# Four graph layers with residuals and layer norms over 32 graphs

A Trainium2 kernel in Tile, and a series of changes to it. Each change is traced through the code, then its result is given.

For each of 32 graphs with 512 nodes and 256 features, the kernel runs a neighbour-sum layer, a four-head additive attention, an eight-head attention weighted by the adjacency and a final attention layer, each with a residual and a layer norm. TensorE writes its matmuls and transposes into eight PSUM banks: two slots of two banks in `ps_s` and two slots of one bank each in `ps_t` and `ps_m`. ScalarE and VectorE empty those banks, ScalarE computes the exponentials, and GpSimd adds rows and the second layer's residual in SBUF. SBUF tiles of one tag share a fixed number of slots: a tile takes a slot at its first write, and the slot is free again once every access of the earlier tile has run. The order between engines follows from the tracked reads and writes of each tile and from these slot releases.

## The inputs

The reference program's inputs, by name, type and shape:

~~~text
x: float32 [32, 512, 256]
adj: float32 [32, 512, 512]
nodemask: int32 [32, 512]
L0_gnn_eps: float32 [1]
L0_gnn_W1: float32 [256, 512]
L0_gnn_b1: float32 [512]
L0_gnn_W2: float32 [512, 256]
L0_gnn_b2: float32 [256]
L1_gnn_W: float32 [256, 4, 64]
L1_gnn_a_src: float32 [4, 64]
L1_gnn_a_dst: float32 [4, 64]
L1_gnn_bias: float32 [256]
L2_gnn_Wq: float32 [256, 256]
L2_gnn_Wk: float32 [256, 256]
L2_gnn_Wv: float32 [256, 256]
L2_gnn_Wo: float32 [256, 256]
L2_gnn_bo: float32 [256]
L3_gnn_W: float32 [256, 256]
~~~

## The kernel

This version passes the check below.

~~~python
import math
from contextlib import ExitStack
import concourse.bass as bass
import concourse.tile as tile
from concourse import mybir
from concourse.masks import make_identity
from concourse._compat import with_exitstack
F32 = mybir.dt.float32
I32 = mybir.dt.int32
AF = mybir.ActivationFunctionType
ALU = mybir.AluOpType
AX = mybir.AxisListType
P = 128
NEG = -1e30
SLOPE = 0.2
LN_EPS = 1e-5
ADJ_EPS = 1e-6
EDGE = 0.5
H1 = 4
H2 = 8
def row_bcast(ap, n):
    return bass.AP(tensor=ap.tensor, offset=ap.offset, ap=[[0, P], [1, n]])
@with_exitstack
def four_layer_graph_kernel(
    ctx: ExitStack,
    tc: tile.TileContext,
    x: bass.AP,
    adj: bass.AP,
    nodemask: bass.AP,
    eps0: bass.AP,
    w1: bass.AP,
    b1: bass.AP,
    w2: bass.AP,
    b2: bass.AP,
    wg: bass.AP,
    a_src: bass.AP,
    a_dst: bass.AP,
    gbias: bass.AP,
    wq: bass.AP,
    wk: bass.AP,
    wv: bass.AP,
    wo: bass.AP,
    bo: bass.AP,
    w3: bass.AP,
    out: bass.AP,
):
    nc = tc.nc
    B, N, D = x.shape
    NC = N // P
    DC = D // P
    DH = w1.shape[1]
    HC = DH // P
    F1 = D // H1
    F2 = D // H2
    QSCALE = 1.0 / math.sqrt(F2)
    const = ctx.enter_context(tc.tile_pool(name="const", bufs=1))
    big = ctx.enter_context(tc.tile_pool(name="big", bufs=2))
    wide = ctx.enter_context(tc.tile_pool(name="wide", bufs=5))
    mid = ctx.enter_context(tc.tile_pool(name="mid", bufs=2))
    small = ctx.enter_context(tc.tile_pool(name="small", bufs=4))
    ps_s = ctx.enter_context(tc.tile_pool(name="ps_s", bufs=2, space=bass.MemoryType.PSUM))
    ps_t = ctx.enter_context(tc.tile_pool(name="ps_t", bufs=2, space=bass.MemoryType.PSUM))
    ps_m = ctx.enter_context(tc.tile_pool(name="ps_m", bufs=2, space=bass.MemoryType.PSUM))
    def t_bank(name):
        return ps_t.tile([P, N], F32, tag="t", name=name)
    def m_bank(shape, name):
        return ps_m.tile(shape, F32, tag="m", name=name)
    def s_banks(name):
        return ps_s.tile([P, 2, N], F32, tag="s", name=name)
    ident = const.tile([P, P], F32, name="ident")
    make_identity(nc, ident)
    nhalf = const.tile([P, NC], F32, name="nhalf")
    nc.gpsimd.memset(nhalf, -0.5)
    ones = const.tile([P, NC * H2], F32, name="ones")
    nc.gpsimd.memset(ones, 1.0)
    w1_sb = const.tile([P, DC, DH], F32, name="w1_sb")
    nc.scalar.dma_start(w1_sb, w1.rearrange("(c p) f -> p c f", p=P))
    w2_sb = const.tile([P, HC, D], F32, name="w2_sb")
    nc.scalar.dma_start(w2_sb, w2.rearrange("(c p) f -> p c f", p=P))
    b1_sb = const.tile([P, HC], F32, name="b1_sb")
    nc.scalar.dma_start(b1_sb, b1.rearrange("(c p) -> p c", p=P))
    wg_sb = const.tile([P, DC, D], F32, name="wg_sb")
    nc.scalar.dma_start(wg_sb, wg.rearrange("(c p) h f -> p c (h f)", p=P))
    w3_sb = const.tile([P, DC, D], F32, name="w3_sb")
    nc.scalar.dma_start(w3_sb, w3.rearrange("(c p) f -> p c f", p=P))
    b2_bc = const.tile([P, D], F32, name="b2_bc")
    nc.scalar.dma_start(b2_bc, row_bcast(b2, D))
    gb_bc = const.tile([P, D], F32, name="gb_bc")
    nc.scalar.dma_start(gb_bc, row_bcast(gbias, D))
    bo_bc = const.tile([P, D], F32, name="bo_bc")
    nc.scalar.dma_start(bo_bc, row_bcast(bo, D))
    eps_bc = const.tile([P, 1], F32, name="eps_bc")
    nc.scalar.dma_start(eps_bc, row_bcast(eps0, 1))
    eps1 = const.tile([P, 1], F32, name="eps1")
    nc.vector.tensor_scalar_add(eps1, eps_bc, 1.0)
    selfw = const.tile([P, P], F32, name="selfw")
    nc.vector.tensor_scalar_mul(selfw, ident, eps1)
    wa = {}
    for name, a in (("src", a_src), ("dst", a_dst)):
        a_bc = mid.tile([P, D], F32, tag="y", name=f"a_{name}")
        nc.scalar.dma_start(a_bc, row_bcast(a, D))
        prod = mid.tile([P, DC, D], F32, tag="y", name=f"wa_{name}_prod")
        for c in range(DC):
            nc.vector.tensor_mul(prod[:, c, :], wg_sb[:, c, :], a_bc)
        wa[name] = const.tile([P, DC, H1], F32, name=f"wa_{name}")
        nc.vector.tensor_reduce(
            wa[name], prod.rearrange("p c (h f) -> p c h f", h=H1), AX.X, ALU.add
        )
    wsrc_bc = const.tile([P, DC, H1, P], F32, name="wsrc_bc")
    for c in range(DC):
        nc.vector.tensor_copy(
            wsrc_bc[:, c, :, :], wa["src"][:, c, :, None].to_broadcast([P, H1, P])
        )
    wT = {}
    for name, w in (("q", wq), ("k", wk), ("v", wv), ("o", wo)):
        raw = mid.tile([P, DC, D], F32, tag="y", name=f"w{name}_raw")
        nc.scalar.dma_start(raw, w.rearrange("(c p) f -> p c f", p=P))
        wT[name] = const.tile([P, DC, D], F32, name=f"w{name}T")
        pt = t_bank(f"w{name}_t")
        for ci in range(DC):
            for co in range(DC):
                nc.tensor.transpose(
                    pt[:, ci * D + co * P : ci * D + (co + 1) * P],
                    raw[:, co, ci * P : (ci + 1) * P],
                    ident,
                )
        nc.scalar.copy(wT[name].rearrange("p c f -> p (c f)"), pt)
    def blk(i):
        return slice(i * P, (i + 1) * P)
    def features_first(t, g, name):
        r = mid.tile([P, DC, N], F32, tag="xT", name=f"{name}_{g}")
        for d in range(DC):
            pt = t_bank(f"{name}_t_{g}_{d}")
            for c in range(NC):
                nc.tensor.transpose(pt[:, blk(c)], t[:, c, blk(d)], ident)
            nc.scalar.copy(r[:, d, :], pt)
        return r
    def add_row(t, row, g, name):
        r = mid.tile([P, NC, D], F32, tag="xb", name=f"{name}_{g}")
        nc.gpsimd.tensor_add(r, t, row[:, None, :].to_broadcast([P, NC, D]))
        return r
    def layernorm(r, g, name):
        st = small.tile([P, NC, 6], F32, tag="st", name=f"{name}_st_{g}")
        mv = small.tile([P, NC, 2], F32, tag="mv", name=f"{name}_mv_{g}")
        for c in range(NC):
            nc.vector.bn_stats(st[:, c, :], r[:, c, :])
            nc.vector.bn_aggr(mv[:, c, :], st[:, c, :])
        ve = small.tile([P, NC], F32, tag="ve", name=f"{name}_ve_{g}")
        nc.vector.tensor_scalar_add(ve, mv[:, :, 1], LN_EPS)
        rstd = small.tile([P, NC], F32, tag="rstd", name=f"{name}_rstd_{g}")
        nc.gpsimd.tensor_tensor(rstd, ve, nhalf, ALU.pow)
        y = mid.tile([P, NC, D], F32, tag="xcur", name=f"{name}_{g}", bufs=3)
        for c in range(NC):
            nc.vector.tensor_scalar(
                y[:, c, :], r[:, c, :], mv[:, c, 0:1], rstd[:, c : c + 1],
                op0=ALU.subtract, op1=ALU.mult,
            )
        return y
    def project(xT, w, g, name, heads, f):
        v = mid.tile([P, NC, heads, f + 1], F32, tag="aug", name=f"{name}_{g}")
        nc.gpsimd.tensor_copy(
            v[:, :, :, f], ones[:, : NC * heads].rearrange("p (c h) -> p c h", c=NC)
        )
        for c2 in range(NC // 2):
            pv = m_bank([P, 2, D], f"{name}_ps_{g}_{c2}")
            for j in range(2):
                for d in range(DC):
                    nc.tensor.matmul(
                        pv[:, j, :], xT[:, d, blk(2 * c2 + j)], w[:, d, :],
                        start=(d == 0), stop=(d == DC - 1),
                    )
            for j in range(2):
                nc.scalar.copy(
                    v[:, 2 * c2 + j, :, :f], pv[:, j, :].rearrange("p (h f) -> p h f", h=heads)
                )
        return v
    def transposed(e, g, name, weight=None):
        r = big.tile([P, NC, N], F32, tag="pT", name=f"{name}_{g}")
        for jc in range(NC):
            pt = t_bank(f"{name}_t_{g}_{jc}")
            for c in range(NC):
                nc.tensor.transpose(pt[:, blk(c)], e[:, c, blk(jc)], ident)
            if weight is None:
                nc.scalar.copy(r[:, jc, :], pt)
            else:
                nc.vector.scalar_tensor_tensor(
                    r[:, jc, :], weight[:, jc, :], ADJ_EPS, pt, op0=ALU.add, op1=ALU.mult
                )
        return r
    def attend(eT, v, h, f, y, g, name):
        po = m_bank([P, NC, f + 1], f"{name}_ps_{g}")
        for c in range(NC):
            for jc in range(NC):
                nc.tensor.matmul(
                    po[:, c, :], eT[:, jc, blk(c)], v[:, jc, h, :],
                    start=(jc == 0), stop=(jc == NC - 1),
                )
        rd = small.tile([P, NC, 1], F32, tag="rd", name=f"{name}_rd_{g}")
        nc.vector.reciprocal(rd, po[:, :, f : f + 1])
        nc.vector.tensor_mul(y[:, :, h, :], po[:, :, :f], rd.to_broadcast([P, NC, f]))
    for g in range(B):
        xg = mid.tile([P, NC, D], F32, tag="xin", name=f"x_{g}")
        nc.sync.dma_start(xg, x[g].rearrange("(c p) d -> p c d", p=P))
        A = big.tile([P, NC, N], F32, tag="A", name=f"A_{g}")
        nc.sync.dma_start(A, adj[g].rearrange("(c p) m -> p c m", p=P))
        nm_i = mid.tile([P, N], I32, tag="nmi", name=f"nm_i_{g}")
        nc.sync.dma_start(nm_i, row_bcast(nodemask[g], N))
        AT = big.tile([P, NC, N], F32, tag="AT", name=f"AT_{g}")
        for m in range(NC):
            pt = t_bank(f"AT_t_{g}_{m}")
            for c in range(NC):
                nc.tensor.transpose(pt[:, blk(c)], A[:, c, blk(m)], ident)
            nc.scalar.copy(AT[:, m, :], pt)
        noedge = big.tile([P, NC, N], F32, tag="noedge", name=f"noedge_{g}", bufs=1)
        nc.vector.tensor_scalar(noedge, A, EDGE, NEG, op0=ALU.is_le, op1=ALU.mult)
        nonode = mid.tile([P, N], F32, tag="nonode", name=f"nonode_{g}")
        nc.vector.tensor_scalar(nonode, nm_i, 0.0, NEG, op0=ALU.is_equal, op1=ALU.mult)
        xb = add_row(xg, b2_bc, g, "xb0")
        hT = mid.tile([P, DC, N], F32, tag="r", name=f"hT_{g}", bufs=3)
        for d in range(DC):
            ph = m_bank([P, N], f"hT_ps_{g}_{d}")
            for m in range(NC):
                nc.tensor.matmul(ph, xg[:, m, blk(d)], AT[:, m, :], start=(m == 0), stop=False)
            for m in range(NC):
                nc.tensor.matmul(
                    ph[:, blk(m)], xg[:, m, blk(d)], selfw, start=False, stop=(m == NC - 1)
                )
            nc.scalar.copy(hT[:, d, :], ph)
        h1T = wide.tile([P, HC, N], F32, tag="wide", name=f"h1T_{g}")
        for f in range(HC):
            ph = m_bank([P, N], f"h1T_ps_{g}_{f}")
            for d in range(DC):
                nc.tensor.matmul(
                    ph, w1_sb[:, d, blk(f)], hT[:, d, :], start=(d == 0), stop=(d == DC - 1)
                )
            nc.scalar.activation(h1T[:, f, :], ph, AF.Relu, bias=b1_sb[:, f : f + 1])
        r = mid.tile([P, NC, D], F32, tag="r", name=f"r0_{g}", bufs=3)
        for c2 in range(NC // 2):
            py = m_bank([P, 2, D], f"y0_ps_{g}_{c2}")
            for j in range(2):
                for f in range(HC):
                    nc.tensor.matmul(
                        py[:, j, :], h1T[:, f, blk(2 * c2 + j)], w2_sb[:, f, :],
                        start=(f == 0), stop=(f == HC - 1),
                    )
            nc.vector.tensor_add(r[:, 2 * c2 : 2 * c2 + 2, :], py, xb[:, 2 * c2 : 2 * c2 + 2, :])
        xc = layernorm(r, g, "x1")
        xT = features_first(xc, g, "xT1")
        xb = add_row(xc, gb_bc, g, "xb1")
        v = project(xT, wg_sb, g, "h1", H1, F1)
        pe = m_bank([P, NC, H1], f"edst_ps_{g}")
        for c in range(NC):
            for d in range(DC):
                nc.tensor.matmul(
                    pe[:, c, :], xT[:, d, blk(c)], wa["dst"][:, d, :],
                    start=(d == 0), stop=(d == DC - 1),
                )
        edst = small.tile([P, NC, H1], F32, tag="edst", name=f"edst_{g}")
        nc.scalar.copy(edst, pe)
        y = mid.tile([P, NC, H1, F1], F32, tag="y", name=f"y1_{g}")
        for hp in range(H1 // 2):
            ps = s_banks(f"esrc_{g}_{hp}")
            for j in range(2):
                for d in range(DC):
                    nc.tensor.matmul(
                        ps[:, j, :], wsrc_bc[:, d, 2 * hp + j, :], xT[:, d, :],
                        start=(d == 0), stop=(d == DC - 1),
                    )
            for j in range(2):
                h = 2 * hp + j
                z = wide.tile([P, NC, N], F32, tag="wide", name=f"z1_{g}_{h}")
                for c in range(NC):
                    nc.vector.scalar_tensor_tensor(
                        z[:, c, :], ps[:, j, :], edst[:, c, h : h + 1], noedge[:, c, :],
                        op0=ALU.add, op1=ALU.add,
                    )
                nc.vector.scalar_tensor_tensor(z, z, SLOPE, z, op0=ALU.mult, op1=ALU.max)
                nmax = small.tile([P, NC], F32, tag="nmax", name=f"nmax1_{g}_{h}")
                nc.vector.tensor_reduce(nmax, z, AX.X, ALU.max, negate=True)
                for c in range(NC):
                    nc.scalar.activation(
                        z[:, c, :], z[:, c, :], AF.Exp, bias=nmax[:, c : c + 1]
                    )
                eT = transposed(z, f"{g}_{h}", "eT1")
                attend(eT, v, h, F1, y, f"{g}_{h}", "o1")
        r = mid.tile([P, NC, D], F32, tag="r", name=f"r1_{g}", bufs=3)
        nc.gpsimd.tensor_add(r, y.rearrange("p c h f -> p c (h f)"), xb)
        xc = layernorm(r, g, "x2")
        xT = features_first(xc, g, "xT2")
        xb = add_row(xc, bo_bc, g, "xb2")
        qkT = {}
        for name in ("q", "k"):
            qkT[name] = mid.tile([P, DC, N], F32, tag=f"{name}T", name=f"{name}T_{g}", bufs=1)
            for o in range(DC):
                pq = m_bank([P, N], f"{name}T_ps_{g}_{o}")
                for d in range(DC):
                    nc.tensor.matmul(
                        pq, wT[name][:, d, blk(o)], xT[:, d, :],
                        start=(d == 0), stop=(d == DC - 1),
                    )
                nc.scalar.copy(qkT[name][:, o, :], pq)
        v = project(xT, wT["v"], g, "v2", H2, F2)
        y = mid.tile([P, NC, H2, F2], F32, tag="y", name=f"y2_{g}")
        for hp in range(H2 // 2):
            e = [
                wide.tile([P, NC, N], F32, tag="wide", name=f"e2_{g}_{2 * hp + j}")
                for j in range(2)
            ]
            for c in range(NC):
                ps = s_banks(f"s2_{g}_{hp}_{c}")
                for j in range(2):
                    o, p0 = divmod((2 * hp + j) * F2, P)
                    nc.tensor.matmul(
                        ps[:, j, :],
                        qkT["q"][p0 : p0 + F2, o, blk(c)],
                        qkT["k"][p0 : p0 + F2, o, :],
                        start=True, stop=True,
                    )
                nmax = small.tile([P, 2], F32, tag="nmax", name=f"nmax2_{g}_{hp}_{c}")
                nc.vector.tensor_reduce(nmax, ps, AX.X, ALU.max, negate=True)
                nms = small.tile([P, 2], F32, tag="nms", name=f"nms2_{g}_{hp}_{c}")
                nc.vector.tensor_scalar_mul(nms, nmax, QSCALE)
                for j in range(2):
                    nc.scalar.activation(
                        e[j][:, c, :], ps[:, j, :], AF.Exp, bias=nms[:, j : j + 1], scale=QSCALE
                    )
            for j in range(2):
                h = 2 * hp + j
                eT = transposed(e[j], f"{g}_{h}", "eT2", weight=AT)
                attend(eT, v, h, F2, y, f"{g}_{h}", "o2")
        yT = features_first(y.rearrange("p c h f -> p c (h f)"), g, "yT2")
        r = mid.tile([P, NC, D], F32, tag="r", name=f"r2_{g}", bufs=3)
        for c2 in range(NC // 2):
            py = m_bank([P, 2, D], f"o2p_ps_{g}_{c2}")
            for j in range(2):
                for d in range(DC):
                    nc.tensor.matmul(
                        py[:, j, :], yT[:, d, blk(2 * c2 + j)], wT["o"][:, d, :],
                        start=(d == 0), stop=(d == DC - 1),
                    )
            nc.vector.tensor_add(r[:, 2 * c2 : 2 * c2 + 2, :], py, xb[:, 2 * c2 : 2 * c2 + 2, :])
        xc = layernorm(r, g, "x3")
        xT = features_first(xc, g, "xT3")
        iT = mid.tile([P, DC, N], F32, tag="r", name=f"iT_{g}", bufs=3)
        for o in range(DC):
            pq = m_bank([P, N], f"iT_ps_{g}_{o}")
            for d in range(DC):
                nc.tensor.matmul(
                    pq, w3_sb[:, d, blk(o)], xT[:, d, :], start=(d == 0), stop=(d == DC - 1)
                )
            nc.scalar.copy(iT[:, o, :], pq)
        z = wide.tile([P, NC, N], F32, tag="wide", name=f"z3_{g}")
        for c2 in range(NC // 2):
            ps = s_banks(f"s3_{g}_{c2}")
            for j in range(2):
                for d in range(DC):
                    nc.tensor.matmul(
                        ps[:, j, :], iT[:, d, blk(2 * c2 + j)], xT[:, d, :],
                        start=(d == 0), stop=(d == DC - 1),
                    )
            cs = slice(2 * c2, 2 * c2 + 2)
            nc.vector.tensor_mul(z[:, cs, :], ps, A[:, cs, :])
            nc.gpsimd.tensor_add(z[:, cs, :], z[:, cs, :], nonode[:, None, :].to_broadcast([P, 2, N]))
        nmax = small.tile([P, NC], F32, tag="nmax", name=f"nmax3_{g}")
        nc.vector.tensor_reduce(nmax, z, AX.X, ALU.max, negate=True)
        den = small.tile([P, NC], F32, tag="den", name=f"den3_{g}")
        for c in range(NC):
            nc.scalar.activation(
                z[:, c, :], z[:, c, :], AF.Exp, bias=nmax[:, c : c + 1],
                accum_out=den[:, c : c + 1],
            )
        rd = small.tile([P, NC], F32, tag="rd3", name=f"rd3_{g}")
        nc.vector.reciprocal(rd, den)
        eT = transposed(z, g, "eT3")
        r = mid.tile([P, NC, D], F32, tag="r", name=f"r3_{g}", bufs=3)
        for c2 in range(NC // 2):
            py = m_bank([P, 2, D], f"o3_ps_{g}_{c2}")
            for j in range(2):
                for t in range(NC):
                    nc.tensor.matmul(
                        py[:, j, :], eT[:, t, blk(2 * c2 + j)], xc[:, t, :],
                        start=(t == 0), stop=(t == NC - 1),
                    )
            for j in range(2):
                c = 2 * c2 + j
                nc.vector.scalar_tensor_tensor(
                    r[:, c, :], py[:, j, :], rd[:, c : c + 1], xc[:, c, :],
                    op0=ALU.mult, op1=ALU.add,
                )
        xc = layernorm(r, g, "x4")
        nc.sync.dma_start(out[g].rearrange("(c p) d -> p c d", p=P), xc)
_INS = [
    "x", "adj", "nodemask",
    "L0_gnn_eps", "L0_gnn_W1", "L0_gnn_b1", "L0_gnn_W2", "L0_gnn_b2",
    "L1_gnn_W", "L1_gnn_a_src", "L1_gnn_a_dst", "L1_gnn_bias",
    "L2_gnn_Wq", "L2_gnn_Wk", "L2_gnn_Wv", "L2_gnn_Wo", "L2_gnn_bo",
    "L3_gnn_W",
]
_OUTS = [((32, 512, 256), "float32")]
def kernel(**inputs):
    import numpy as _np
    import concourse.bacc as _bacc
    import concourse.tile as _tile
    from concourse import mybir as _mybir
    from concourse.bass_utils import run_bass_kernel_spmd as _run
    nc = _bacc.Bacc("TRN2", target_bir_lowering=False, num_devices=1)
    arrays, args = {}, []
    for name in _INS:
        a = _np.ascontiguousarray(inputs[name])
        arrays[f"in_{name}_dram"] = a
        args.append(nc.dram_tensor(f"in_{name}_dram", a.shape, _mybir.dt.from_np(a.dtype), kind="ExternalInput").ap())
    for i, (shape, dtype) in enumerate(_OUTS):
        dt = _mybir.dt.from_np(_np.dtype(dtype))
        args.append(nc.dram_tensor(f"out_{i}_dram", shape, dt, kind="ExternalOutput").ap())
    with _tile.TileContext(nc) as tc:
        four_layer_graph_kernel(tc, *args)
    r = _run(nc, [arrays], core_ids=[0])
    got = tuple(r.results[0][f"out_{i}_dram"] for i in range(len(_OUTS)))
    return got[0]
~~~

## The check

Each version is built for the chip and then run in the instruction-level simulator with its race detector on. The run must end, and the outputs must be finite and agree with the reference within bounds. A version can fail by a data race (a PSUM bank conflict among them), a semaphore race, a deadlock, NaN or inf, wrong values, a read of memory that it has not written, or a refusal by the build. The simulator fills memory that was never written with NaN and refuses most reads of bytes that still belong to an earlier tile. Tile gives a tile its slot at its first write; tiles of one tag take their slots in the order in which the code first writes them, while other ready work may be reordered; a deadlock over slots is found when the kernel is built.

## Change 1, to the kernel above

~~~diff
--- before.py
+++ after.py
@@ -97,9 +97,9 @@
     nc.vector.tensor_scalar_mul(selfw, ident, eps1)
     wa = {}
     for name, a in (("src", a_src), ("dst", a_dst)):
-        a_bc = mid.tile([P, D], F32, tag="y", name=f"a_{name}")
+        a_bc = mid.tile([P, D], F32, tag="mid", name=f"a_{name}")
         nc.scalar.dma_start(a_bc, row_bcast(a, D))
-        prod = mid.tile([P, DC, D], F32, tag="y", name=f"wa_{name}_prod")
+        prod = mid.tile([P, DC, D], F32, tag="mid", name=f"wa_{name}_prod")
         for c in range(DC):
             nc.vector.tensor_mul(prod[:, c, :], wg_sb[:, c, :], a_bc)
         wa[name] = const.tile([P, DC, H1], F32, name=f"wa_{name}")
@@ -113,7 +113,7 @@
         )
     wT = {}
     for name, w in (("q", wq), ("k", wk), ("v", wv), ("o", wo)):
-        raw = mid.tile([P, DC, D], F32, tag="y", name=f"w{name}_raw")
+        raw = mid.tile([P, DC, D], F32, tag="mid", name=f"w{name}_raw")
         nc.scalar.dma_start(raw, w.rearrange("(c p) f -> p c f", p=P))
         wT[name] = const.tile([P, DC, D], F32, name=f"w{name}T")
         pt = t_bank(f"w{name}_t")
@@ -128,7 +128,7 @@
     def blk(i):
         return slice(i * P, (i + 1) * P)
     def features_first(t, g, name):
-        r = mid.tile([P, DC, N], F32, tag="xT", name=f"{name}_{g}")
+        r = mid.tile([P, DC, N], F32, tag="mid", name=f"{name}_{g}")
         for d in range(DC):
             pt = t_bank(f"{name}_t_{g}_{d}")
             for c in range(NC):
@@ -136,7 +136,7 @@
             nc.scalar.copy(r[:, d, :], pt)
         return r
     def add_row(t, row, g, name):
-        r = mid.tile([P, NC, D], F32, tag="xb", name=f"{name}_{g}")
+        r = mid.tile([P, NC, D], F32, tag="mid", name=f"{name}_{g}")
         nc.gpsimd.tensor_add(r, t, row[:, None, :].to_broadcast([P, NC, D]))
         return r
     def layernorm(r, g, name):
@@ -216,7 +216,7 @@
         nonode = mid.tile([P, N], F32, tag="nonode", name=f"nonode_{g}")
         nc.vector.tensor_scalar(nonode, nm_i, 0.0, NEG, op0=ALU.is_equal, op1=ALU.mult)
         xb = add_row(xg, b2_bc, g, "xb0")
-        hT = mid.tile([P, DC, N], F32, tag="r", name=f"hT_{g}", bufs=3)
+        hT = mid.tile([P, DC, N], F32, tag="mid", name=f"hT_{g}")
         for d in range(DC):
             ph = m_bank([P, N], f"hT_ps_{g}_{d}")
             for m in range(NC):
@@ -234,7 +234,7 @@
                     ph, w1_sb[:, d, blk(f)], hT[:, d, :], start=(d == 0), stop=(d == DC - 1)
                 )
             nc.scalar.activation(h1T[:, f, :], ph, AF.Relu, bias=b1_sb[:, f : f + 1])
-        r = mid.tile([P, NC, D], F32, tag="r", name=f"r0_{g}", bufs=3)
+        r = mid.tile([P, NC, D], F32, tag="mid", name=f"r0_{g}")
         for c2 in range(NC // 2):
             py = m_bank([P, 2, D], f"y0_ps_{g}_{c2}")
             for j in range(2):
@@ -300,7 +300,7 @@
                     )
                 nc.scalar.copy(qkT[name][:, o, :], pq)
         v = project(xT, wT["v"], g, "v2", H2, F2)
-        y = mid.tile([P, NC, H2, F2], F32, tag="y", name=f"y2_{g}")
+        y = mid.tile([P, NC, H2, F2], F32, tag="mid", name=f"y2_{g}")
         for hp in range(H2 // 2):
             e = [
                 wide.tile([P, NC, N], F32, tag="wide", name=f"e2_{g}_{2 * hp + j}")
@@ -329,7 +329,7 @@
                 eT = transposed(e[j], f"{g}_{h}", "eT2", weight=AT)
                 attend(eT, v, h, F2, y, f"{g}_{h}", "o2")
         yT = features_first(y.rearrange("p c h f -> p c (h f)"), g, "yT2")
-        r = mid.tile([P, NC, D], F32, tag="r", name=f"r2_{g}", bufs=3)
+        r = mid.tile([P, NC, D], F32, tag="mid", name=f"r2_{g}")
         for c2 in range(NC // 2):
             py = m_bank([P, 2, D], f"o2p_ps_{g}_{c2}")
             for j in range(2):
@@ -341,7 +341,7 @@
             nc.vector.tensor_add(r[:, 2 * c2 : 2 * c2 + 2, :], py, xb[:, 2 * c2 : 2 * c2 + 2, :])
         xc = layernorm(r, g, "x3")
         xT = features_first(xc, g, "xT3")
-        iT = mid.tile([P, DC, N], F32, tag="r", name=f"iT_{g}", bufs=3)
+        iT = mid.tile([P, DC, N], F32, tag="mid", name=f"iT_{g}")
         for o in range(DC):
             pq = m_bank([P, N], f"iT_ps_{g}_{o}")
             for d in range(DC):
@@ -372,7 +372,7 @@
         rd = small.tile([P, NC], F32, tag="rd3", name=f"rd3_{g}")
         nc.vector.reciprocal(rd, den)
         eT = transposed(z, g, "eT3")
-        r = mid.tile([P, NC, D], F32, tag="r", name=f"r3_{g}", bufs=3)
+        r = mid.tile([P, NC, D], F32, tag="mid", name=f"r3_{g}")
         for c2 in range(NC // 2):
             py = m_bank([P, 2, D], f"o3_ps_{g}_{c2}")
             for j in range(2):
~~~

Setup tiles, `features_first` and `add_row` results, `hT`, `r0`, `y2`, `r2`, `iT` and `r3` move to one tag, `mid`, with the pool's two slots. Two things are to be checked: whether a `mid` slot can be free for `r0` given the remaining reads of `xb0` and `hT`, and whether one can be free for `yT2` given the remaining reads of `y2` and `xb2`.

`xb0` and `hT` take the two `mid` slots. The first write of `r0` is the `nc.vector.tensor_add` at `c2` = 0, which leaves half of `xb0` unread. Its `py` sums over all `HC` blocks of `h1T`, and each block came from matmuls over both halves of `hT`. Every read of `hT` thus precedes that write, and `r0` takes its slot.

`y2` gets the slot of `xT2`, since its first write needs `v` and, by the order of the banks of tag `m`, comes after every `q`, `k` and `v` matmul that reads `xT2`. `xb2` and `y2` then hold both slots when `yT2` is due. `xb2` is read by the adds into `r2`, which need `yT2`, so only `y2` can give way. Eight transposes read `y2`, four into each of two `pt` banks. The first write of `yT2` is `nc.scalar.copy(r[:, d, :], pt)` at `d` = 0. `ps_t` has two slots, and the last `attend` needed every earlier bank emptied, so the transposes for `d` = 1 can run before that copy. `y2` is then fully read and `yT2` takes its slot. For `r2`, the two `py` tiles fit the two `ps_m` slots, so all reads of `yT2` can end before the first add.

Verdict: it passes the check.

Result: the version passed the check.

## Change 2, on top of change 1

~~~diff
--- before.py
+++ after.py
@@ -97,9 +97,9 @@
     nc.vector.tensor_scalar_mul(selfw, ident, eps1)
     wa = {}
     for name, a in (("src", a_src), ("dst", a_dst)):
-        a_bc = mid.tile([P, D], F32, tag="mid", name=f"a_{name}")
+        a_bc = mid.tile([P, D], F32, tag="y", name=f"a_{name}")
         nc.scalar.dma_start(a_bc, row_bcast(a, D))
-        prod = mid.tile([P, DC, D], F32, tag="mid", name=f"wa_{name}_prod")
+        prod = mid.tile([P, DC, D], F32, tag="y", name=f"wa_{name}_prod")
         for c in range(DC):
             nc.vector.tensor_mul(prod[:, c, :], wg_sb[:, c, :], a_bc)
         wa[name] = const.tile([P, DC, H1], F32, name=f"wa_{name}")
@@ -128,7 +128,7 @@
     def blk(i):
         return slice(i * P, (i + 1) * P)
     def features_first(t, g, name):
-        r = mid.tile([P, DC, N], F32, tag="mid", name=f"{name}_{g}")
+        r = mid.tile([P, DC, N], F32, tag="xT", name=f"{name}_{g}")
         for d in range(DC):
             pt = t_bank(f"{name}_t_{g}_{d}")
             for c in range(NC):
@@ -136,7 +136,7 @@
             nc.scalar.copy(r[:, d, :], pt)
         return r
     def add_row(t, row, g, name):
-        r = mid.tile([P, NC, D], F32, tag="mid", name=f"{name}_{g}")
+        r = mid.tile([P, NC, D], F32, tag="xb", name=f"{name}_{g}")
         nc.gpsimd.tensor_add(r, t, row[:, None, :].to_broadcast([P, NC, D]))
         return r
     def layernorm(r, g, name):
@@ -257,7 +257,7 @@
                 )
         edst = small.tile([P, NC, H1], F32, tag="edst", name=f"edst_{g}")
         nc.scalar.copy(edst, pe)
-        y = mid.tile([P, NC, H1, F1], F32, tag="y", name=f"y1_{g}")
+        y = mid.tile([P, NC, H1, F1], F32, tag="mid", name=f"y1_{g}")
         for hp in range(H1 // 2):
             ps = s_banks(f"esrc_{g}_{hp}")
             for j in range(2):
@@ -283,7 +283,7 @@
                     )
                 eT = transposed(z, f"{g}_{h}", "eT1")
                 attend(eT, v, h, F1, y, f"{g}_{h}", "o1")
-        r = mid.tile([P, NC, D], F32, tag="r", name=f"r1_{g}", bufs=3)
+        r = mid.tile([P, NC, D], F32, tag="mid", name=f"r1_{g}")
         nc.gpsimd.tensor_add(r, y.rearrange("p c h f -> p c (h f)"), xb)
         xc = layernorm(r, g, "x2")
         xT = features_first(xc, g, "xT2")
~~~

The `a_bc` and `prod` tiles return to tag `y`, `features_first` to `xT` and `add_row` to `xb`, while `y1` and `r1` join the two-slot tag `mid`. Two things are to be checked: whether `r1` can take a `mid` slot while `y1` is still to be read, and whether `yT2` and then `r2` can get slots given the remaining reads of `y2` and `xb2`.

`y1` is first written by the `attend` of head 0. That head depends on `xT1`, the transposed layer norm of `r0`, so `hT` and `r0` have been read in full and both `mid` slots can be empty. `y1` takes one. `nc.gpsimd.tensor_add(r, y.rearrange("p c h f -> p c (h f)"), xb)` reads `y1` and `xb1`, and `xb1` lies in tag `xb`. The other `mid` slot is therefore free for `r1`.

`y2` follows from `xT2`, hence from the layer norm of `r1`, so it finds both slots empty and holds one. `yT2` belongs to tag `xT`: `xT1` was consumed before `r1`, so one of its two slots is free whatever still reads `y2`. `r2` takes the second `mid` slot, and `xb2`, which its adds read, sits in tag `xb`. `iT` needs `xT3`, made from `r2`, so both slots are empty again for `iT` and `r3`. The tags `mid`, `y`, `xT` and `xb` take 8, 4, 8 and 8 KiB, equal to the 8, 8 and 12 of `mid`, `y` and `r` in the version it starts from.

Verdict: it passes the check.

Result: the version passed the check.

## Change 3, on top of change 1

~~~diff
--- before.py
+++ after.py
@@ -329,7 +329,7 @@
                 eT = transposed(e[j], f"{g}_{h}", "eT2", weight=AT)
                 attend(eT, v, h, F2, y, f"{g}_{h}", "o2")
         yT = features_first(y.rearrange("p c h f -> p c (h f)"), g, "yT2")
-        r = mid.tile([P, NC, D], F32, tag="mid", name=f"r2_{g}")
+        r = mid.tile([P, NC, D], F32, tag="r", name=f"r2_{g}", bufs=3)
         for c2 in range(NC // 2):
             py = m_bank([P, 2, D], f"o2p_ps_{g}_{c2}")
             for j in range(2):
~~~

The tile `r2` moves from the two-slot tag `mid` to the tag `r` with `bufs=3`, which `r1` also uses, and every other tile keeps its tag. Two things are to be checked: whether `r2` can get an `r` slot alongside `r1`, and whether a `mid` slot can be free for the first write of `yT2` given the remaining reads of `y2` and `xb2`.

Tag `r` holds `r1` and `r2` only, and it has three slots of 4 KiB. `r1` is written before `r2` in each graph, and its last reads are in the layer norm "x2". Even while `r1` is held, two `r` slots remain for `r2`. No byte is added: `r1` already gave `r` its three slots, and `y2` keeps each `mid` slot at 4 KiB.

`xb2` and `y2` hold both `mid` slots before `yT2`. The adds into `r2` are the only readers of `xb2`, and their `py` needs `yT2`, so `xb2` stays. `y2` is read by four transposes for `d` = 0 and four for `d` = 1, each group into its own `pt`. `ps_t` has two slots, both emptied once the last `attend` has its `eT`, so both groups can finish before `nc.scalar.copy(r[:, d, :], pt)` first writes `yT2`. That frees the slot of `y2`. The next `mid` tile is `xT3`; it needs all of `r2`, by which time `xb2` and `yT2` have been read.

Verdict: it passes the check.

Result: the version passed the check.

## Change 4, to the kernel above

~~~diff
--- before.py
+++ after.py
@@ -329,7 +329,7 @@
                 eT = transposed(e[j], f"{g}_{h}", "eT2", weight=AT)
                 attend(eT, v, h, F2, y, f"{g}_{h}", "o2")
         yT = features_first(y.rearrange("p c h f -> p c (h f)"), g, "yT2")
-        r = mid.tile([P, NC, D], F32, tag="r", name=f"r2_{g}", bufs=3)
+        r = mid.tile([P, NC, D], F32, tag="mid", name=f"r2_{g}")
         for c2 in range(NC // 2):
             py = m_bank([P, 2, D], f"o2p_ps_{g}_{c2}")
             for j in range(2):
~~~

The tile `r2` moves from the three-slot tag `r` to a new tag, `mid`, which no other tile uses and which takes the pool's two slots. Two things are to be checked: whether all pools still fit in a partition of SBUF with the two added slots, and whether `hT`, `r0`, `r1`, `iT` and `r3` still find free `r` slots in their order of first writes.

The new tag has one tile, `[P, NC, D]` in `F32`: 4 KiB a partition in two slots, 8 KiB. Tag `r` keeps its three slots for the other tiles, so nothing is given back. Pool `mid` already needs 8 KiB each for `y`, `xT`, `xb` and `xin`, 12 each for `xcur` and `r`, 8.25 for `aug`, and 4 each for `nmi`, `nonode`, `qT` and `kT`. That is 80.25 KiB, and now 8 more.

Before it, `big` takes 56 KiB, `wide` 40, and `const` 20.3 plus 2 per block of `HC` for `w1_sb` and `w2_sb`. The Trainium skill's page "SBUF — State Buffer" gives about 208 KiB usable, which leaves 91.7 minus 2 per block. Two or more blocks leave at most 87.7, too little for `mid`; a single block would leave 1.4 for `small`, which needs 1.6 with its tiles padded to 32 bytes.

Slots of `r` are no obstacle: `hT`, `r0` and `r1` take three, and `iT` and `r3` reuse those of `hT` and `r0`, long since read. The space decides, and the build cannot place the pools.

Verdict: the build refuses it.

Result: the version was refused by the build.

~~~text
ValueError: Not enough space for pool "mid" with 88.25 kb per partition, max_allocated=0 in MemoryType.SB. There was 83.53125 kb per partition left
  Pool allocated at kernel.py:59
  line 416, in kernel: four_layer_graph_kernel(tc, *args)
~~~
